# A change to a kernel

A Trainium2 kernel in raw Bass. Each change is traced through the code before it is run; then its result is given, and at the end why.

## The inputs

From the reference program:

~~~python
kernel_name = 'mk_prb_d1_jaxref_r8_dca872'
_drawn_inputs = setup_inputs
def setup_inputs(seed: int=0):
    np.random.seed(seed)
    _w = jnp.asarray
    def _L0_attn_setup():
        import jax, jax.numpy as jnp
        import numpy as np
        EMB = 128
        HEADS = 16
        HEAD_SIZE = EMB // HEADS
        B, T = (2, 256)
        key = jax.random.key(seed)
        k1, k2, k3 = jax.random.split(key, 3)
        x = jax.random.normal(k1, (B, T, EMB), dtype=jnp.float32)
        w_qkv = jax.random.normal(k2, (EMB, 3 * EMB), dtype=jnp.float32) * EMB ** (-0.5)
        w_proj = jax.random.normal(k3, (EMB, EMB), dtype=jnp.float32) * EMB ** (-0.5)
        b_proj = jnp.zeros((EMB,), dtype=jnp.float32)
        return {'x': x, 'w_qkv': w_qkv, 'w_proj': w_proj, 'b_proj': b_proj}
    _L0_attn_in = _L0_attn_setup()
    def _L0_ffn_setup():
        import jax, jax.numpy as jnp
        import numpy as np
        HIDDEN = 128
        INTER = 512
        N_EXPERTS = 8
        TOP_K = 2
        INIT_STD = 0.02
        key = jax.random.key(seed)
        ks = jax.random.split(key, 6)
        x = jax.random.normal(ks[0], (2, 128, HIDDEN), dtype=jnp.float32)
        Wg = jax.random.normal(ks[1], (N_EXPERTS, HIDDEN), dtype=jnp.float32) * INIT_STD
        W1 = jax.random.normal(ks[2], (N_EXPERTS, HIDDEN, INTER), dtype=jnp.float32) * INIT_STD
        b1 = jnp.zeros((N_EXPERTS, INTER), dtype=jnp.float32)
        W2 = jax.random.normal(ks[3], (N_EXPERTS, INTER, HIDDEN), dtype=jnp.float32) * INIT_STD
        b2 = jnp.zeros((N_EXPERTS, HIDDEN), dtype=jnp.float32)
        return {'x': x, 'Wg': Wg, 'W1': W1, 'b1': b1, 'W2': W2, 'b2': b2}
    _L0_ffn_in = _L0_ffn_setup()
    _d = {'L0_attn_x': _L0_attn_in['x'], 'L0_attn_w_qkv': _L0_attn_in['w_qkv'], 'L0_attn_w_proj': _L0_attn_in['w_proj'], 'L0_attn_b_proj': _L0_attn_in['b_proj'], 'L0_ffn_Wg': _L0_ffn_in['Wg'], 'L0_ffn_W1': _L0_ffn_in['W1'], 'L0_ffn_b1': _L0_ffn_in['b1'], 'L0_ffn_W2': _L0_ffn_in['W2'], 'L0_ffn_b2': _L0_ffn_in['b2']}
    _x0 = _d['L0_attn_x']
    _d['L0_attn_x'] = jax.random.normal(jax.random.fold_in(jax.random.key(seed), 1), (4, 1024, 128), dtype=_x0.dtype)
    del _x0
    return _d
def setup_inputs(seed=0):
    import zlib
    import numpy as np
    out = dict(_drawn_inputs(seed))
    spreads = {'L0_attn_b_proj': (0.0, 0.1), 'L0_ffn_b1': (0.0, 0.483), 'L0_ffn_b2': (0.0, 0.1)}
    factors = {}
    for name, (base, spread) in spreads.items():
        noise = np.random.default_rng([zlib.crc32(name.encode()), seed]).standard_normal(out[name].shape)
        drawn = base * np.exp(spread * noise) if base else spread * noise
        out[name] = jnp.asarray(drawn.astype(out[name].dtype))
    for name, factor in factors.items():
        out[name] = (out[name] * factor).astype(out[name].dtype)
    return out
~~~

## The kernel

This version passes the check below. Parts that the changes do not touch are left out, as marked.

~~~python
from contextlib import ExitStack
import concourse.bass as bass
import numpy as np
from concourse import mybir
F32 = mybir.dt.float32
F32R = mybir.dt.float32r
I32 = mybir.dt.int32
ACT = mybir.ActivationFunctionType
ALU = mybir.AluOpType
AX = mybir.AxisListType
B, T, C = 4, 1024, 128
TOK = B * T
P = 128
NT = TOK // P
TPB = T // P
H, D = 16, 8
HG = 4
G4 = H // HG
UNITS = B * G4
E, I = 8, 512
CH = I // P
W = 512
# ... lines 23 to 25 left out
MASKED = -1.0e30
BK = 256
# ... lines 28 to 35 stand in the diff
K_ID, K_MASK, K_U, K_ONE = 0, P, 2 * P, 3 * P
K_RANK = 4 * P
# ... lines 38 to 44 stand in the diff
DIAG = [s for s, (c, j, q, n) in enumerate(SUB) if q == P * j]
MAXES = [(i, 0, P * (i + 1), True, 0) for i in range(4)] + \
# ... lines 47 to 58 stand in the diff
    parts += [("relay", n) for n in range(2)] + [("clear",), ("fetch",), ("relay", 2)]
    parts += [("norm", 1), ("xt", 2), ("stats", 2), ("xt", 3), ("vg", 0), ("norm", 2), ("stats", 3), ("xt", 4), ("vg", 1),
# ... lines 61 to 70 left out
    parts = []
# ... lines 72 to 74 left out
def unit_parts(n):
    parts, f, nf = [], GROUP_OF.get(n), GROUP_OF.get(n + 1)
# ... lines 77 to 80 left out
    def take(count):
        group, todo[:] = todo[:count], todo[count:]
        return group
# ... lines 84 to 89 left out
    def late_values():
        if n > 0:
            parts.extend([("values", n - 1, NS - 1), ("evacuate", n - 1, 1)])
    if n >= 1 and n + 2 < UNITS:
        parts.append(("relay", n + 2))
# ... lines 95 to 108 stand in the diff
        if n == 0:
            count = 8 if s < 4 else 6
        group = take(count)
        if not any(x[0] in full_array for x in parts[here:]):
# ... lines 113 to 120 left out
        if s == 0 and n > 0:
            parts.append(("rows", n, 1))
        if s == 3 and n == 0:
            parts.append(("rows", 0, 1))
        if s == 7 and n + 1 < UNITS:
# ... lines 126 to 135 stand in the diff
            parts.append(("columns", n // G4 - 1, 1))
        if s == 6:
            parts.append(("turn", n, 0))
# ... lines 139 to 148 left out
        if nf is not None and s == 7:
            parts.append(("load_rows", nf))
            if nf == 0:
                parts.extend([("reload",), ("load_up", 0), ("load_down", 0)])
        if nf is not None and s in (10, 11):
            parts.append(("rows_in", nf, s - 10))
        if n < 2:
# ... lines 156 to 166 stand in the diff
    return parts
def schedule():
    parts = setup_parts()
    for n in range(UNITS):
        parts += unit_parts(n)
# ... lines 172 to 178 stand in the diff
         "project": "D", "rows_in": "D", "down": "D"}
AUX = [x for x in SCHED if x[0] in FREES]
AUXI = {x: i for i, x in enumerate(AUX)}
NEXT_AUX = {x: next((y for y in SCHED[i:] if y[0] in FREES), None) for i, x in enumerate(SCHED) if x[0] == "warm"}
WARM = 3
D_AFTER = {x: sum(FREES[y[0]] == "D" for y in AUX[:i + 1]) for i, x in enumerate(AUX)}
A_AFTER = {x: sum(FREES[y[0]] == "A" for y in AUX[:i + 1]) for i, x in enumerate(AUX)}
PAIRS = [x for x in SCHED if x[0] in ("scores", "hidden")]
PAIRI = {x: i for i, x in enumerate(PAIRS)}
# ... lines 188 to 202 left out
def wait(eng, sem, value):
    if value > 0:
        eng.wait_ge(sem, value)
def bcast(ap, n):
    return ap.unsqueeze(len(ap.shape)).to_broadcast([*ap.shape, n])
def mid(ap, n):
    return ap.unsqueeze(1).to_broadcast([ap.shape[0], n, ap.shape[1]])
def layer_kernel(nc, x, w_qkv, w_proj, b_proj, Wg, W1, b1, W2, b2, consts, out):
    ctx = ExitStack()
    with ctx:
        def sb(name, shape, dt=F32):
            return ctx.enter_context(nc.sbuf_tensor(name, shape, dt))
        def sem(name):
            return ctx.enter_context(nc.semaphore(name))
        cst = sb("cst", [P, CONSTS])
        ident, cmask = cst[:, K_ID:K_ID + P], cst[:, K_MASK:K_MASK + P]
# ... lines 219 to 238 stand in the diff
        mneg, mT = sb("mneg", [P, HG, D, 4]), sb("mT", [P, P])
        junk = sb("junk", [P, 3, P])
        ot, rden = sb("ot", [P, 2, W]), sb("rden", [P, 4, HG])
        attn, attnT = sb("attn", [P, TPB, G4, HG, D]), sb("attnT", [P, T])
        hid = sb("hid", [P, GB, CH, BK])
# ... lines 244 to 255 stand in the diff
        tmp = probs[:, :, :, :].rearrange("p a b w -> p (a b w)")
        def gtile(i):
            return tmp[:, i * NT * E:(i + 1) * NT * E].rearrange("p (t e) -> p t e", e=E)
        logits, eq, first1, rest, first2, slotv, ebc = (gtile(i) for i in range(7))
        scan = [tmp[:, 2048 + 512 * i:2048 + 8 * 52 + 512 * i].rearrange("p (t e) -> p t e", e=E) for i in range(2)]
        tmp2 = tmp[:, 3072:4096]
        top1, top2, c1, c2, dlt, ex, den, pos = (tmp2[:, 32 * i:32 * i + 32] for i in range(8))
        cnt8, cnts, nb, cumex, cuminc, basep = (tmp2[:, 256 + 16 * i:256 + 16 * i + 8] for i in range(6))
# ... lines 264 to 278 stand in the diff
        c_loaded, s_loaded, w_loaded = sem("c_loaded"), sem("s_loaded"), sem("w_loaded")
        w1_loaded, p_loaded, b_stored, xs_zero = sem("w1_loaded"), sem("p_loaded"), sem("b_stored"), sem("xs_zero")
        chain, small_zero, smallT_ready, smallT_done = sem("chain"), sem("small_zero"), sem("smallT_ready"), sem("smallT_done")
        pchain, mv_ready, rstd_ready, xn_ready = sem("pchain"), sem("mv_ready"), sem("rstd_ready"), sem("xn_ready")
        wall_ready, wh_done, wl_done = sem("wall_ready"), sem("wh_done"), sem("wl_done")
        w1h_done, w1l_done, w1_stored = sem("w1h_done"), sem("w1l_done"), sem("w1_stored")
        zeroed = sem("zeroed")
        cnt_ready, dlt_ready, ex_ready, slots_ready = sem("cnt_ready"), sem("dlt_ready"), sem("ex_ready"), sem("slots_ready")
        scattered, reloaded, based, gathered = sem("scattered"), [sem(f"reloaded{b}") for b in range(B)], sem("based"), [sem(f"gathered{b}") for b in range(B)]
        relayed = [sem(f"relayed{i}") for i in range(3)]
        aux_ready, aux_d, aux_a, high_done = sem("aux_ready"), sem("aux_d"), sem("aux_a"), sem("high_done")
        sc_ready, sc_done, sel_done, pv_done, ot_evac = sem("sc_ready"), sem("sc_done"), sem("sel_done"), sem("pv_done"), sem("ot_evac")
        mrow_done, negh_done, mneg_ready = sem("mrow_done"), sem("negh_done"), sem("mneg_ready")
# ... lines 292 to 298 stand in the diff
            return aux[AUXI[part] % 3]
        def pair(part):
            return sc[PAIRI[part] % 2]
        @block.sync
        def _(sp):
            for b in range(B):
                sp.dma_start(xn[:, TPB * b:TPB * b + TPB, :], x_v[:, b]).then_inc(x_loaded[b], 16)
                if b == 0:
                    sp.dma_start(wall[:, 0:C], w_qkv[:, C:2 * C]).then_inc(w_loaded, 16)
                    sp.dma_start(wall[:, C:2 * C], w_qkv[:, 0:C]).then_inc(w_loaded, 16)
                    sp.dma_start(wall[:, 2 * C:3 * C], w_qkv[:, 2 * C:3 * C]).then_inc(w_loaded, 16)
# ... lines 310 to 312 left out
            sp.dma_start(b_scr[:, :, 0:CH].rearrange("e p c -> p e c"),
                         b1T.rearrange("p (e c) -> p e c", c=CH)).then_inc(b_stored, 16)
            sp.dma_start(b_scr[:, :, CH:CH + C], b2.unsqueeze(1).to_broadcast([E, P, C])).then_inc(b_stored, 16)
            experts = {}
            for part in SCHED:
                what = part[0]
                if what == "relay":
                    n = part[1]
                    i, rows = n % 3, slice(32 * (n % G4), 32 * (n % G4) + 32)
                    if n < 3:
                        sp.wait_ge(zeroed, 9)
                    else:
                        sp.wait_ge(sc_ready, both(PAIRI, n - 3, NS - 1))
                    if n % G4 == 0:
                        sp.wait_ge(aux_d, D_AFTER["qk", n // G4, 1, 1])
                    for r in range(3):
                        sp.dma_start(kT[i][r:P:4, :].bitcast(F32), (kqh, kql, kqh)[r][rows, 0, :].bitcast(F32)) \
                            .then_inc(relayed[i], 16)
                        sp.dma_start(qT[i][r:P:4, :].bitcast(F32), (kqh, kqh, kql)[r][rows, 1, :].bitcast(F32)) \
                            .then_inc(relayed[i], 16)
                    sp.dma_start(qT[i][3:P:4, :].bitcast(F32), mid(zero[0:32, :], T // P)).then_inc(relayed[i], 16)
# ... lines 334 to 341 stand in the diff
                    sp.dma_start(qT[n % 3][3:P:4, W * c:W * c + W].bitcast(F32), mT[:, :].bitcast(F32)) \
                        .then_inc(rows_set[c], 16)
# ... lines 344 to 348 left out
                elif what == "reload":
                    sp.wait_ge(scattered, 16 * TOPK * NT)
                    for b in range(B):
# ... lines 352 to 396 stand in the diff
                        sp.wait_ge(comb2_done, b + 1)
                    else:
                        sp.wait_ge(aux_d, D_AFTER["project", b, 1])
                    sp.dma_start(out_v[:, b], res[:, TPB * b:TPB * b + TPB, :]).then_inc(stored, 16)
            sp.wait_ge(stored, 16 * B)
        @block.gpsimd
# ... lines 403 to 412 stand in the diff
                    i = part[1]
                    t = slice(TPB * i, TPB * i + TPB)
# ... lines 415 to 432 left out
                elif what == "scatter":
                    t, k = part[1:]
# ... lines 435 to 444 stand in the diff
                    block_ = probs[:, s % 2, 2 * half:2 * half + 2, 0:P]
                    nc.gpsimd.affine_select(out=block_, in_=block_, compare_op=ALU.is_ge, fill=0.0, base=0,
                                            pattern=[[0, 2], [1, P]], channel_multiplier=-1).then_inc(sel_done, 1)
                elif what == "load_up":
                    f = part[1]
                    if f <= B:
                        b = f - 1
                        if b >= 0:
                            pool.wait_ge(reloaded[b], 16)
                            if b == 0:
                                pool.wait_ge(p_loaded, 32)
# ... lines 456 to 471 stand in the diff
            act.wait_ge(small_zero, 1)
            act.dma_start(small[0:32, :], b1.rearrange("e (c p) -> (e c) p", p=P)).then_inc(s_loaded, 16)
            act.dma_start(small[64:72, :], Wg).then_inc(s_loaded, 16)
            for part in SCHED:
# ... lines 476 to 479 left out
                elif what == "xt":
                    r = part[1]
                    act.wait_ge(aux_ready, AUXI[part] + 1)
                    nc.scalar.copy(xh[:, W * r:W * r + W], bank(part)[:, :]).then_inc(high_done, 1)
                elif what == "qk":
                    b, j, c = part[1:]
                    act.wait_ge(aux_ready, AUXI[part] + 1)
# ... lines 487 to 489 left out
                elif what == "vg":
                    tiles = VG_TILES[part[1]]
# ... lines 492 to 509 left out
                elif what == "rows":
                    act.wait_ge(aux_ready, AUXI[part] + 1)
                    i = ROWS[part]
                    for c in range(2):
                        before = sum(1 for x, k in ROWS.items() if k < i and x[2] == c)
                        wait(act, rows_set[c], 16 * before)
                    nc.scalar.copy(mT[:, :].bitcast(F32R), bank(part)[:, 0:P]).then_inc(aux_a, 1)
                elif what == "scores":
                    n, s, half = part[1:]
                    cols = SUB[s][3]
                    if (n, s) == (0, 0):
                        act.wait_ge(slots_ready, 1)
                    act.wait_ge(sc_ready, PAIRI[part] + 1)
                    if s >= 2:
                        act.wait_ge(pv_done, VALS["values", n, s - 2] + 1)
                    elif n > 0:
                        act.wait_ge(pv_done, VALS["values", n - 1, NS - 2 + s] + 1)
                    nc.scalar.activation(probs[:, s % 2, 2 * half:2 * half + 2, 0:cols], pair(part)[:, :, 0:cols],
                                         ACT.Exp).then_inc(sc_done, 1)
# ... lines 529 to 543 stand in the diff
                    act.wait_ge(pv_done, VALS["values", n, 3 if c == 0 else NS - 1] + 1)
                    if ("turn", n - 1, c) in TURNS:
                        act.wait_ge(aux_ready, AUXI["turn", n - 1, c] + 1)
# ... lines 547 to 557 stand in the diff
                    act.wait_ge(aux_ready, AUXI[part] + 1)
                    nc.scalar.copy(attnT[:, W * c:W * c + W], bank(part)[:, :]).then_inc(aux_a, 1)
        @block.tensor
        def _(pe):
            def aux_free(part):
                i = AUXI[part] - 3
                if i >= 0:
                    if FREES[AUX[i][0]] == "D":
                        pe.wait_ge(aux_d, D_AFTER[AUX[i]])
# ... lines 567 to 579 left out
            for part in SCHED:
# ... lines 581 to 583 left out
                if what == "xt":
                    r = part[1]
                    pe.wait_ge(xn_ready, r + 1)
                    for t in range(4):
                        last_ = nc.tensor.transpose(bank(part)[:, P * t:P * t + P], xn[:, 4 * r + t, :], ident)
# ... lines 589 to 597 left out
                elif what == "vg":
                    for i, t in enumerate(VG_TILES[part[1]]):
# ... lines 600 to 603 left out
                        last_ = split_tokens(dst, tok)
# ... lines 605 to 633 left out
                elif what == "values":
                    n, s = part[1:]
                    c, j, q, cols = SUB[s]
# ... lines 637 to 642 left out
                    for h in range(HG):
                        at = H * VD * (TPB * (n // G4) + j) + VD * (HG * (n % G4) + h)
                        last_ = nc.tensor.matmul(ov[32 * h:32 * h + 32, W - cols:W], v[:, at:at + 32],
# ... lines 646 to 654 left out
                elif what == "turn":
                    n, c = part[1:]
                    pe.wait_ge(ot_evac, EVAC["evacuate", n, c] + 1)
                    for t in range(4):
                        last_ = nc.tensor.transpose(bank(part)[:, P * t:P * t + P], ot[:, c, P * t:P * t + P], ident)
                    last_.then_inc(aux_ready, 1)
                elif what == "columns":
                    b, c = part[1:]
                    pe.wait_ge(aux_d, D_AFTER["turn", G4 * b + G4 - 1, c])
                    for t in range(4):
                        last_ = nc.tensor.transpose(bank(part)[:, P * t:P * t + P],
                                                    attn[:, 4 * c + t].rearrange("p g h d -> p (g h d)"), ident)
                    last_.then_inc(aux_ready, 1)
                elif what == "project":
                    b, c = part[1:]
                    pe.wait_ge(aux_a, A_AFTER["columns", b, c])
                    if PROJ[part] == 0:
                        pe.wait_ge(p_loaded, 32)
                    for t in range(4):
                        tok = slice(W * c + P * t, W * c + P * t + P)
                        last_ = nc.tensor.matmul(bank(part)[:, P * t:P * t + P], attnT[:, tok], wp[:, :],
                                                 start=True, stop=True)
                    last_.then_inc(aux_ready, 1)
# ... lines 678 to 704 stand in the diff
            links = [0]
            def link(ins):
# ... lines 707 to 715 left out
            def top_two():
# ... lines 717 to 726 left out
                nc.vector.reduce_sum(cnt8, sel.rearrange("p t e -> p e t"), axis=AX.X).then_inc(cnt_ready, 1)
            def slots():
                dve.wait_ge(aux_d, D_AFTER["prefix",])
# ... lines 730 to 737 left out
                for i, d in enumerate((1, 2, 4, 8, 16)):
                    src, dst = scan[i % 2], scan[1 - i % 2]
                    link(nc.vector.tensor_tensor(dst[:, 16:16 + NT, :], src[:, 16:16 + NT, :],
                                                 src[:, 16 - d:16 - d + NT, :], ALU.add))
                link(nc.vector.tensor_tensor(slotv, scan[1][:, 16:16 + NT, :], mid(basep, NT), ALU.add))
                for k, first in enumerate((first1, first2)):
# ... lines 744 to 750 stand in the diff
                link(nc.vector.tensor_copy(eb[:, :], ebf))
                dve.wait_ge(ex_ready, 1)
# ... lines 753 to 755 left out
            def low_part(part, dst, high, cols):
                dve.wait_ge(high_done, HIGH[part] + 1)
                nc.vector.tensor_tensor(dst, bank(part)[:, 0:cols], high.bitcast(F32), ALU.subtract).then_inc(aux_d, 1)
            def negated_maxima(n, c):
                i = 2 * n + c
                dve.wait_ge(aux_d, LAST_MAX[n, c])
                wait(dve, aux_ready, AUXI["rows", n, 0] + 1 if c else (AUXI["rows", n - 1, 1] + 1 if n else 0))
                nc.vector.reduce_max(mrow[:, :, :], maxes[:, 4 * c:4 * c + 4].rearrange("p t s h -> p t h s"),
                                     axis=AX.X).then_inc(mrow_done, 1)
# ... lines 765 to 772 left out
            for part in SCHED:
                what = part[0]
                if what == "stats":
                    i = part[1]
                    dve.wait_ge(x_loaded[i], 16)
                    for t in range(TPB * i, TPB * i + TPB):
                        last_ = nc.vector.bn_stats(stats[:, t, :], xn[:, t, :])
                    link(last_)
                    for t in range(TPB * i, TPB * i + TPB):
                        last_ = nc.vector.bn_aggr(meanvar[:, t, :], stats[:, t, :])
# ... lines 783 to 803 left out
                elif what == "qk":
                    b, j, c = part[1:]
                    cols = slice(W * c, W * c + W)
                    low_part(part, kql[:, j, cols], kqh[:, j, cols], W)
                elif what == "max":
                    n, m = part[1:]
                    s, h = divmod(m, HG)
                    i, _, cols, diagonal, slot = MAXES[s]
# ... lines 812 to 830 left out
                elif what == "turn":
                    n, c = part[1:]
                    src = bank(part)[:, :].rearrange("p (t h r) -> p t h r", h=HG, r=32)
                    dve.wait_ge(aux_ready, AUXI[part] + 1)
                    nc.vector.reciprocal(rden[:, :, :], src[:, :, :, D]).then_inc(rden_done, 1)
                    dve.wait_ge(rden_done, TURNS[part] + 1)
                    nc.vector.tensor_tensor(attn[:, 4 * c:4 * c + 4, n % G4], src[:, :, :, 0:D], bcast(rden[:, :, :], D),
                                            ALU.mult).then_inc(aux_d, 1)
                elif what == "project":
                    b, c = part[1:]
                    dve.wait_ge(aux_ready, AUXI[part] + 1)
                    dve.wait_ge(based, 2 * b + c + 1)
                    if b == B - 1:
                        dve.wait_ge(comb2_done, B)
                    dst = res[:, TPB * b + 4 * c:TPB * b + 4 * c + 4, :]
                    nc.vector.tensor_tensor(dst, bank(part)[:, :].rearrange("p (t c) -> p t c", c=C), dst,
# ... lines 847 to 863 stand in the diff
                        dve.wait_ge(based, 2 * B)
                    for k in range(TOPK):
                        if k == 1:
                            dve.wait_ge(comb1_done, b + 1)
                        for t in range(TPB * b, TPB * b + TPB):
                            last_ = nc.vector.scalar_tensor_tensor(out=res[:, t, :], in0=yg[k][:, t, :],
                                                                   scalar=r12[:, k, t:t + 1], in1=res[:, t, :],
                                                                   op0=ALU.mult, op1=ALU.add)
                        last_.then_inc((comb1_done, comb2_done)[k], 1)
_INS = ["L0_attn_x", "L0_attn_w_qkv", "L0_attn_w_proj", "L0_attn_b_proj", "L0_ffn_Wg", "L0_ffn_W1", "L0_ffn_b1",
        "L0_ffn_W2", "L0_ffn_b2"]
def shape_constants():
    c = np.zeros((P, CONSTS), np.float32)
    c[:, K_ID:K_ID + P] = np.eye(P)
    c[:, K_MASK:K_MASK + P] = np.triu(np.full((P, P), MASKED), 1)
    c[:, K_U:K_U + P] = np.triu(np.ones((P, P)), 1)
    c[:, K_ONE:K_ONE + P] = 1
# ... lines 881 to 887 stand in the diff
    from concourse.bass_utils import run_bass_kernel_spmd
    nc = bacc.Bacc("TRN2", target_bir_lowering=False, num_devices=1)
    arrays, args = {}, []
    for name in _INS:
        a = np.ascontiguousarray(inputs[name])
        arrays[f"in_{name}"] = a
        args.append(nc.dram_tensor(f"in_{name}", a.shape, mybir.dt.from_np(a.dtype), kind="ExternalInput").ap())
    arrays["shape_consts"] = shape_constants()
    args.append(nc.dram_tensor("shape_consts", (P, CONSTS), F32, kind="ExternalInput").ap())
    args.append(nc.dram_tensor("out_0", (B, T, C), F32, kind="ExternalOutput").ap())
# ... lines 898 to 900 left out
~~~

## The check

Each version is built for the chip and then run in the instruction-level simulator with its race detector on. The run must end, and the outputs must be finite and agree with the reference within bounds. A version can fail by a data race, a semaphore race, a deadlock, NaN or inf, wrong values, a read of memory that it has not written, or a refusal by the build. The simulator fills memory that was never written with NaN and refuses most reads of bytes that still belong to an earlier tile.

## Change 1, to the kernel above

~~~diff
--- before.py
+++ after.py
@@ -28,8 +28,10 @@
 TOPK = 2
 NBLK = (TOPK * TOK - E) // BK + E
 GB = 4
-NGRP = (NBLK + GB - 1) // GB
 SLOTS = NBLK * BK
+XW = C + 1
+SPARE = 6
+BACK = TOPK * TOK + SPARE * P
 THR = TOK // BK
 VD = D + 1
 VPAD = 32
@@ -38,7 +40,8 @@
 K_THR = K_RANK + E
 K_LOWER = K_THR + THR
 K_BLK = K_LOWER + E * E
-CONSTS = K_BLK + NGRP * GB
+K_DEST = K_BLK + NBLK
+CONSTS = K_DEST + TOPK * NT + SPARE
 SUB = [(0, j, P * j, W - P * j) for j in range(4)] + [(1, j, W, W) for j in range(4)] + \
       [(1, j, P * j, T - P * j) for j in range(4, TPB)]
 NS = len(SUB)
@@ -47,12 +50,24 @@
         [x for i in range(4, TPB) for x in ((i, 0, W, False, 1), (i, W, P * (i + 1) - W, True, 0))]
 NM = HG * len(MAXES)
 HALF_M = HG * 4
-FFN_UNIT = list(range(3, 3 + NGRP))
+FFN_UNIT = list(range(3, UNITS - 1))
 GROUP_OF = {u: f for f, u in enumerate(FFN_UNIT)}
-GATHER_UNIT = FFN_UNIT[-1] + 1
+NGRP = len(FFN_UNIT)
+FIRST = [NBLK * f // NGRP for f in range(NGRP + 1)]
 VG_TILES = [list(range(t, min(t + 3, NT))) for t in range(0, NT, 3)]
 def blocks_of(f):
-    return range(GB * f, min(GB * f + GB, NBLK))
+    return range(FIRST[f], FIRST[f + 1])
+def uses(f, i):
+    return sum(FIRST[g + 1] - FIRST[g] > i for g in range(f + 1))
+def user_before(f, i):
+    for g in range(f - 1, -1, -1):
+        if FIRST[g + 1] - FIRST[g] > i:
+            return g, FIRST[g] + i
+    return None
+def subs_before(f):
+    return BK // P * FIRST[f]
+def half_of(f, i):
+    return [b for b in blocks_of(f) if (b - FIRST[f]) // 2 == i]
 def setup_parts():
     parts = [("weights",), ("stats", 0), ("stats", 1), ("norm", 0), ("xt", 0), ("xt", 1)]
     parts += [("qk", 0, j, c) for c in range(2) for j in range(2)]
@@ -95,14 +110,15 @@
     if f is not None:
         for b in blocks_of(f):
             parts.append(("hidden", f, b))
-            if b % GB == 1:
+            if b - FIRST[f] == 1:
                 late_values()
-            group = take(3)
+            group = take(12 // len(blocks_of(f)))
             parts.extend(group + after_maxima(group))
         if f + 1 < NGRP:
             parts.append(("load_up", f + 1))
     subs = [(b, u) for b in blocks_of(f) for u in range(BK // P)] if f is not None else []
-    full_array = ("rows_in", "turn", "columns", "project", "qk", "down")
+    full_array = ("rows_in", "turn", "columns", "project", "qk", "down", "hidden")
+    step_of = (2, 3, 4, 5, 7, 8) if len(subs) == 6 else range(2, 2 + len(subs))
     here = 0
     for s in range(NS):
         count = -(-len(todo) // (NS - s))
@@ -126,10 +142,10 @@
             parts.append(("rows", n + 1, 0))
         if s == 1 and n > 0:
             parts.append(("turn", n - 1, 1))
-        if 2 <= s < 2 + len(subs):
-            parts.append(("down", f) + subs[s - 2])
-            if s - 2 in (3, len(subs) - 1):
-                parts.append(("store_rows", f, int(s - 2 > 3)))
+        if subs and s - 1 in step_of:
+            parts.append(("send", f) + subs[step_of.index(s - 1)])
+        if subs and s in step_of:
+            parts.append(("down", f) + subs[step_of.index(s)])
         if s == 4:
             parts.append(("evacuate", n, 0))
         if s == 3 and n % G4 == 0 and n > 0:
@@ -156,11 +172,10 @@
             i = 4 + 30 * n + (5 * s + 1) // 2
             for x in range(i, 4 + 30 * n + (5 * s + 6) // 2):
                 parts.append(("scatter", x, 0))
-        if n >= GATHER_UNIT:
-            i = 2 * ((n - GATHER_UNIT) * NS + s)
-            parts.extend(("gather",) + divmod(x, TOPK) for x in range(i, min(i + 2, TOPK * NT)))
-        if n == UNITS - 1 and s in (0, 3, 6, 10):
-            b = (0, 3, 6, 10).index(s)
+        if n == UNITS - 1 and s == 0:
+            parts.extend(("fetch_back", b) for b in range(B))
+        if n == UNITS - 1 and s in (4, 6, 8, 10):
+            b = (4, 6, 8, 10).index(s)
             parts.append(("combine", b))
             if b < B - 1:
                 parts.append(("store", b))
@@ -172,7 +187,7 @@
     n = UNITS - 1
     parts += [("values", n, NS - 1), ("evacuate", n, 1), ("turn", n, 1),
               ("columns", B - 1, 1), ("project", B - 1, 1), ("store", B - 1)]
-    scatters = iter([(t, k) for t in range(NT) for k in range(TOPK)])
+    scatters = iter([(t, k) for k in range(TOPK) for t in range(NT)])
     return [("scatter",) + next(scatters) if x[0] == "scatter" else x for x in parts]
 SCHED = schedule()
 FREES = {"xt": "D", "qk": "D", "vg": "A", "max": "D", "prefix": "D", "rows": "A", "turn": "D", "columns": "A",
@@ -219,20 +234,23 @@
         upper, ones = cst[:, K_U:K_U + P], cst[:, K_ONE:K_ONE + P]
         rank8, thr = cst[:, K_RANK:K_RANK + E], cst[:, K_THR:K_THR + THR]
         lower8 = cst[:, K_LOWER:K_LOWER + E * E].rearrange("p (a b) -> p a b", b=E)
-        blk_no = cst[0:1, K_BLK:K_BLK + NGRP * GB]
+        blk_no = cst[0:1, K_BLK:K_BLK + NBLK]
+        dest = [cst[:, K_DEST + NT * k:K_DEST + NT * k + NT] for k in range(TOPK)]
+        spare = cst[:, K_DEST + TOPK * NT:K_DEST + TOPK * NT + SPARE]
         wall = sb("wall", [P, 3 * C + E])
         wh, wl = sb("wh", [P, 3 * C + E], F32R), sb("wl", [P, 3 * C + E], F32R)
         wp, bp = sb("wp", [P, C]), sb("bp", [P, C])
         small, smallT = sb("small", [P, P]), sb("smallT", [P, 72])
         b1T, wgT = smallT[:, 0:32], smallT[:, 64:72]
-        xn = sb("xn", [P, NT, C])
+        xrow = sb("xrow", [P, NT, XW])
+        xn = xrow[:, :, 0:C]
         xh, xl = sb("xh", [P, TOK], F32R), sb("xl", [P, TOK], F32R)
         stats = sb("stats", [P, NT, 6])
         meanvar, rstd, veps, half_ = sb("meanvar", [P, NT, 2]), sb("rstd", [P, NT]), sb("veps", [P, NT]), sb("half", [P, E])
         kqh, kql = sb("kqh", [P, 2, T], F32R), sb("kql", [P, 2, T], F32R)
         kT = [sb(f"kT{i}", [P, T], F32R) for i in range(3)]
         qT = [sb(f"qT{i}", [P, T], F32R) for i in range(3)]
-        zero = sb("zero", [P, P])
+        zero = sb("zero", [P, C])
         v = sb("v", [P, NT * H * VD + VPAD])
         probs = sb("probs", [P, 2, HG, W])
         maxes, mrow = sb("maxes", [P, TPB, 3, HG]), sb("mrow", [P, 4, HG])
@@ -244,12 +262,13 @@
         w1b = [sb(f"w1b{i}", [P, 2, I], F32R) for i in range(GB)]
         w2b = [sb(f"w2b{i}", [P, CH, C]) for i in range(GB)]
         bias = [sb(f"bias{i}", [P, CH + C]) for i in range(GB)]
-        xsin = sb("xsin", [P, 2 * GB, C])
+        xsin, back = sb("xsin", [P, 2 * GB, XW]), sb("back", [P, 2, 2 * GB], I32)
         xsh, xsl = sb("xsh", [P, GB * BK], F32R), sb("xsl", [P, GB * BK], F32R)
         ysb = sb("ysb", [P, 2 * GB, C])
         r12 = sb("r12", [P, TOPK, NT])
-        posi, eb = sb("posi", [P, TOPK, NT], I32), sb("eb", [1, NGRP * GB], I32)
+        posi, eb = sb("posi", [P, TOPK, NT], I32), sb("eb", [1, NBLK], I32)
         w1_in = hid[:, :, :, :].rearrange("p a b c -> p (a b c)").rearrange("p (e i) -> p e i", i=I)
+        zrow = ysb[:, :, :].rearrange("p a c -> p (a c)")[:, 0:SPARE * XW].rearrange("p (v c) -> p v c", c=XW)
         res = xn
         yg = [xh[:, :].bitcast(F32).rearrange("p (t c) -> p t c", c=C),
               xl[:, :].bitcast(F32).rearrange("p (t c) -> p t c", c=C)]
@@ -264,15 +283,15 @@
         cnts = tmp2[:, 384:400]
         nbc = tmp2[:, 400:528].rearrange("p (e j) -> p e j", j=THR)
         ctmp = tmp2[:, 528:592].rearrange("p (a b) -> p a b", b=E)
-        ebf = tmp2[0:1, 592:592 + NGRP * GB]
-        ebc = tmp2[0:1, 640:640 + NGRP * GB * E].rearrange("p (b e) -> p b e", e=E)
+        ebf = tmp2[0:1, 592:592 + NBLK]
+        ebc = tmp2[0:1, 640:640 + NBLK * E].rearrange("p (b e) -> p b e", e=E)
         sc = [ctx.enter_context(nc.psum_tensor(f"sc{i}", [P, 2, W], F32)) for i in range(2)]
         aux = [ctx.enter_context(nc.psum_tensor(f"aux{i}", [P, W], F32)) for i in range(3)]
         ov = ctx.enter_context(nc.psum_tensor("ov", [P, W], F32))
         w1_scr = nc.dram_tensor("w1_scr", [E, P, 2 * I], F32, kind="Internal").ap()
         b_scr = nc.dram_tensor("b_scr", [E, P, CH + C], F32, kind="Internal").ap()
-        xs = nc.dram_tensor("xs", [SLOTS, C], F32, kind="Internal").ap()
-        ys = nc.dram_tensor("ys", [SLOTS, C], F32, kind="Internal").ap()
+        xs = nc.dram_tensor("xs", [SLOTS, XW], F32, kind="Internal").ap()
+        ys = nc.dram_tensor("ys", [BACK, C], F32, kind="Internal").ap()
         x_v = x.rearrange("b (t p) c -> p b t c", p=P)
         out_v = out.rearrange("b (t p) c -> p b t c", p=P)
         x_loaded = [sem(f"x_loaded{i}") for i in range(B)]
@@ -292,7 +311,8 @@
         rows_set = [sem(f"rows_set{i}") for i in range(2)]
         rden_done = sem("rden_done")
         rows_loaded, up_loaded = sem("rows_loaded"), [sem(f"up_loaded{i}") for i in range(GB)]
-        down_loaded, ys_stored = [sem(f"down_loaded{i}") for i in range(GB)], [sem(f"ys_stored{i}") for i in range(2)]
+        down_loaded = [sem(f"down_loaded{i}") for i in range(GB)]
+        dest_set, back_ready, returned = sem("dest_set"), sem("back_ready"), sem("returned")
         comb1_done, comb2_done, stored = sem("comb1_done"), sem("comb2_done"), sem("stored")
         block = ctx.enter_context(nc.Block())
         def bank(part):
@@ -334,8 +354,10 @@
                 elif what == "fetch":
                     sp.dma_start(w1_in, W1.rearrange("e h i -> h e i")).then_inc(w1_loaded, 16)
                 elif what == "clear":
-                    sp.dma_start(xs.rearrange("(t p) c -> p t c", p=P), mid(zero[:, :], NBLK * BK // P)) \
-                        .then_inc(xs_zero, 16)
+                    sp.wait_ge(dest_set, 2)
+                    tiles = xs.rearrange("(g v p) c -> v p g c", p=P, v=SPARE)
+                    for i in range(SPARE):
+                        sp.dma_start(tiles[i], mid(zrow[:, i, :], SLOTS // P // SPARE)).then_inc(xs_zero, 16)
                 elif what == "rows":
                     n, c = part[1:]
                     sp.wait_ge(aux_a, A_AFTER[part])
@@ -352,45 +374,44 @@
                         sp.dma_start(res[:, TPB * b:TPB * b + TPB, :], x_v[:, b]).then_inc(reloaded[b], 16)
                 elif what == "load_rows":
                     f = part[1]
-                    nb_ = len(blocks_of(f))
                     if f == 0:
                         sp.wait_ge(scattered, 16 * TOPK * NT)
                     else:
                         sp.wait_ge(aux_ready, AUXI["rows_in", f - 1, 1] + 1)
-                    sp.dma_start(xsin[:, 0:2 * nb_, :],
-                                 xs[GB * BK * f:GB * BK * f + BK * nb_].rearrange("(t p) c -> p t c", p=P)) \
+                        sp.wait_ge(back_ready, f)
+                    sp.dma_start(xsin[:, 0:2 * len(blocks_of(f)), :],
+                                 xs[BK * FIRST[f]:BK * FIRST[f + 1]].rearrange("(t p) c -> p t c", p=P)) \
                         .then_inc(rows_loaded, 16)
                 elif what == "load_up":
                     f = part[1]
                     if f == 0:
                         sp.wait_ge(slots_ready, 1)
                         sp.wait_ge(w1_stored, 16 * E)
-                    for b in blocks_of(f):
-                        if b >= GB:
-                            sp.wait_ge(sc_ready, PAIRI["hidden", f - 1, b - GB] + 1)
+                    for i, b in enumerate(blocks_of(f)):
+                        if user_before(f, i):
+                            sp.wait_ge(sc_ready, PAIRI[("hidden",) + user_before(f, i)] + 1)
                         experts[b] = sp.value_load(eb[0:1, b:b + 1], min_val=0, max_val=E - 1)
-                        sp.dma_start(w1b[b % GB][:, :, :].bitcast(F32).rearrange("p a i -> p (a i)"),
+                        sp.dma_start(w1b[i][:, :, :].bitcast(F32).rearrange("p a i -> p (a i)"),
                                      w1_scr[bass.ds(experts[b], 1)].rearrange("o p f -> p (o f)")) \
-                            .then_inc(up_loaded[b % GB], 16)
+                            .then_inc(up_loaded[i], 16)
                 elif what == "load_down":
                     f = part[1]
                     if f == 0:
                         sp.wait_ge(b_stored, 32)
-                    for b in blocks_of(f):
-                        if b >= GB:
-                            sp.wait_ge(aux_d, D_AFTER["down", f - 1, b - GB, 1])
-                        sp.dma_start(w2b[b % GB][:, :, :], W2[bass.ds(experts[b], 1)].rearrange("o (c p) h -> p (o c) h", p=P)) \
-                            .then_inc(down_loaded[b % GB], 16)
-                        sp.dma_start(bias[b % GB][:, :], b_scr[bass.ds(experts[b], 1)].rearrange("o p f -> p (o f)")) \
-                            .then_inc(down_loaded[b % GB], 16)
-                elif what == "store_rows":
-                    f, i = part[1:]
-                    mine = [b for b in blocks_of(f) if b % GB // 2 == i]
-                    nb_ = len(mine)
-                    sp.wait_ge(aux_d, D_AFTER["down", f, mine[-1], 1])
-                    row = GB * BK * f + 2 * BK * i
-                    sp.dma_start(ys[row:row + BK * nb_].rearrange("(t p) c -> p t c", p=P),
-                                 ysb[:, GB * i:GB * i + 2 * nb_, :]).then_inc(ys_stored[i], 16)
+                    for i, b in enumerate(blocks_of(f)):
+                        if user_before(f, i):
+                            sp.wait_ge(aux_d, D_AFTER[("down",) + user_before(f, i) + (1,)])
+                        sp.dma_start(w2b[i][:, :, :], W2[bass.ds(experts[b], 1)].rearrange("o (c p) h -> p (o c) h", p=P)) \
+                            .then_inc(down_loaded[i], 16)
+                        sp.dma_start(bias[i][:, :], b_scr[bass.ds(experts[b], 1)].rearrange("o p f -> p (o f)")) \
+                            .then_inc(down_loaded[i], 16)
+                elif what == "fetch_back":
+                    b = part[1]
+                    sp.wait_ge(returned, 16 * subs_before(NGRP))
+                    sp.wait_ge(aux_ready, AUXI["qk", B - 1, 1, 1] + 1)
+                    rows = ys[TOPK * T * b:TOPK * T * (b + 1)].rearrange("(t p k) c -> k p t c", p=P, k=TOPK)
+                    for k in range(TOPK):
+                        sp.dma_start(yg[k][:, TPB * b:TPB * b + TPB, :], rows[k]).then_inc(gathered[b], 16)
                 elif what == "store":
                     b = part[1]
                     if b < B - 1:
@@ -403,10 +424,14 @@
         def _(pool):
             nc.gpsimd.memset(small[:, :], 0.0).then_inc(small_zero, 1)
             nc.gpsimd.memset(half_[:, :], -0.5).then_inc(pchain, 1)
+            nc.gpsimd.memset(zrow[:, :, 0:C], 0.0)
             nc.gpsimd.memset(zero[:, :], 0.0).then_inc(zeroed, 1)
             for i in range(3):
                 nc.gpsimd.memset(kT[i][:, :].bitcast(F32), 1.0).then_inc(zeroed, 1)
             chains = 1
+            pool.wait_ge(c_loaded, 16)
+            nc.gpsimd.tensor_copy(zrow[:, :, C], spare).then_inc(dest_set, 1)
+            nc.gpsimd.tensor_copy(xrow[:, :, C], dest[0]).then_inc(dest_set, 1)
             for part in SCHED:
                 what = part[0]
                 if what == "stats":
@@ -435,10 +460,14 @@
                     if (t, k) == (0, 0):
                         pool.wait_ge(slots_ready, 1)
                         pool.wait_ge(xn_ready, 2 * B)
-                        pool.wait_ge(xs_zero, 16)
+                        pool.wait_ge(xs_zero, 16 * SPARE)
+                    if (t, k) == (0, 1):
+                        pool.wait_ge(scattered, 16 * NT)
+                        nc.gpsimd.tensor_copy(xrow[:, :, C], dest[1]).then_inc(dest_set, 1)
+                        pool.wait_ge(dest_set, 3)
                     nc.gpsimd.indirect_dma_start(
                         out=xs[:, :], out_offset=bass.IndirectOffsetOnAxis(ap=posi[:, k, t:t + 1], axis=0),
-                        in_=xn[:, t, :], in_offset=None).then_inc(scattered, 16)
+                        in_=xrow[:, t, :], in_offset=None).then_inc(scattered, 16)
                 elif what == "scores" and part[2] in DIAG:
                     s, half = part[2:]
                     pool.wait_ge(sc_done, PAIRI[part] + 1)
@@ -456,16 +485,22 @@
                             for c in range(2):
                                 dst = res[:, TPB * b + 4 * c:TPB * b + 4 * c + 4, :]
                                 nc.gpsimd.tensor_tensor(dst, dst, mid(bp[:, :], 4), ALU.add).then_inc(based, 1)
-                elif what == "gather":
-                    t, k = part[1:]
-                    if (t, k) == (0, 0):
-                        for i in range(2):
-                            pool.wait_ge(ys_stored[i], 16 * NGRP)
-                        pool.wait_ge(aux_ready, AUXI["qk", B - 1, 1, 1] + 1)
+                elif what == "rows_in" and part[2] == 1:
+                    f = part[1]
+                    subs = BK // P * len(blocks_of(f))
+                    pool.wait_ge(rows_loaded, 16 * (f + 1))
+                    if f > 1:
+                        pool.wait_ge(returned, 16 * subs_before(f - 1))
+                    nc.gpsimd.tensor_copy(back[:, f % 2, 0:subs], xsin[:, 0:subs, C]).then_inc(back_ready, 1)
+                elif what == "send":
+                    f, b, u = part[1:]
+                    i = BK // P * (b - FIRST[f]) + u
+                    pool.wait_ge(back_ready, f + 1)
+                    pool.wait_ge(aux_d, D_AFTER["down", f, b, u])
+                    wait(pool, returned, 16 * (BK // P * b + u + 1 - SPARE))
                     nc.gpsimd.indirect_dma_start(
-                        out=yg[k][:, t, :], out_offset=None, in_=ys[:, :],
-                        in_offset=bass.IndirectOffsetOnAxis(ap=posi[:, k, t:t + 1], axis=0)) \
-                        .then_inc(gathered[t // TPB], 16)
+                        out=ys[:, :], out_offset=bass.IndirectOffsetOnAxis(ap=back[:, f % 2, i:i + 1], axis=0),
+                        in_=ysb[:, i, :], in_offset=None).then_inc(returned, 16)
         @block.scalar
         def _(act):
             act.dma_start(cst[:, :], consts).then_inc(c_loaded, 16)
@@ -529,15 +564,16 @@
                 elif what == "hidden":
                     f, b = part[1:]
                     act.wait_ge(sc_ready, PAIRI[part] + 1)
-                    act.wait_ge(down_loaded[b % GB], 32 * (f + 1))
-                    if f == 0:
+                    i = b - FIRST[f]
+                    act.wait_ge(down_loaded[i], 32 * uses(f, i))
+                    if user_before(f, i):
+                        act.wait_ge(aux_ready, AUXI[("down",) + user_before(f, i) + (1,)] + 1)
+                    else:
                         act.wait_ge(w1l_done, E)
-                    else:
-                        act.wait_ge(aux_ready, AUXI["down", f - 1, b - GB, 1] + 1)
                     for ch in range(CH):
-                        last_ = nc.scalar.activation(hid[:, b % GB, ch, :],
+                        last_ = nc.scalar.activation(hid[:, i, ch, :],
                                                      pair(part)[:, ch // 2, BK * (ch % 2):BK * (ch % 2) + BK],
-                                                     ACT.Gelu, bias=bias[b % GB][:, ch:ch + 1])
+                                                     ACT.Gelu, bias=bias[i][:, ch:ch + 1])
                     last_.then_inc(sc_done, 1)
                 elif what == "evacuate":
                     n, c = part[1:]
@@ -547,11 +583,10 @@
                     nc.scalar.copy(ot[:, c, :], ov[:, :]).then_inc(ot_evac, 1)
                 elif what == "rows_in":
                     f, i = part[1:]
-                    cols = P * 2 * len([b for b in blocks_of(f) if b % GB // 2 == i])
+                    cols = BK * len(half_of(f, i))
                     act.wait_ge(aux_ready, AUXI[part] + 1)
                     if f > 0:
-                        last = max(b for b in blocks_of(f - 1) if b % GB // 2 == i)
-                        act.wait_ge(sc_ready, PAIRI["hidden", f - 1, last] + 1)
+                        act.wait_ge(sc_ready, PAIRI["hidden", f - 1, half_of(f - 1, i)[-1]] + 1)
                     nc.scalar.copy(xsh[:, W * i:W * i + cols], bank(part)[:, 0:cols]).then_inc(high_done, 1)
                 elif what == "columns":
                     b, c = part[1:]
@@ -678,27 +713,29 @@
                 elif what == "rows_in":
                     f, i = part[1:]
                     pe.wait_ge(rows_loaded, 16 * (f + 1))
-                    for t in range(2 * len([b for b in blocks_of(f) if b % GB // 2 == i])):
-                        last_ = nc.tensor.transpose(bank(part)[:, P * t:P * t + P], xsin[:, GB * i + t, :], ident)
+                    for t in range(BK // P * len(half_of(f, i))):
+                        last_ = nc.tensor.transpose(bank(part)[:, P * t:P * t + P], xsin[:, GB * i + t, 0:C], ident)
                     last_.then_inc(aux_ready, 1)
                 elif what == "hidden":
                     f, b = part[1:]
                     wait(pe, sc_done, PAIRI[part] - 1)
-                    pe.wait_ge(up_loaded[b % GB], 16 * (f + 1))
-                    pe.wait_ge(aux_d, D_AFTER["rows_in", f, b % GB // 2])
-                    cols = slice(BK * (b % GB), BK * (b % GB) + BK)
+                    i = b - FIRST[f]
+                    pe.wait_ge(up_loaded[i], 16 * uses(f, i))
+                    pe.wait_ge(aux_d, D_AFTER["rows_in", f, i // 2])
+                    cols = slice(BK * i, BK * i + BK)
                     for ch in range(CH):
                         last_ = split_product(pair(part)[:, ch // 2, BK * (ch % 2):BK * (ch % 2) + BK],
-                                              w1b[b % GB][:, 0, P * ch:P * ch + P], w1b[b % GB][:, 1, P * ch:P * ch + P],
+                                              w1b[i][:, 0, P * ch:P * ch + P], w1b[i][:, 1, P * ch:P * ch + P],
                                               xsh[:, cols], xsl[:, cols])
                     last_.then_inc(sc_ready, 1)
                 elif what == "down":
                     f, b, u = part[1:]
                     pe.wait_ge(sc_done, PAIRI["hidden", f, b] + 1)
-                    pe.wait_ge(down_loaded[b % GB], 32 * (f + 1))
+                    i = b - FIRST[f]
+                    pe.wait_ge(down_loaded[i], 32 * uses(f, i))
                     for ch in range(CH):
-                        last_ = nc.tensor.matmul(bank(part)[:, 0:C], hid[:, b % GB, ch, P * u:P * u + P],
-                                                 w2b[b % GB][:, ch, :], start=(ch == 0), stop=(ch == CH - 1))
+                        last_ = nc.tensor.matmul(bank(part)[:, 0:C], hid[:, i, ch, P * u:P * u + P],
+                                                 w2b[i][:, ch, :], start=(ch == 0), stop=(ch == CH - 1))
                     last_.then_inc(aux_ready, 1)
         @block.vector
         def _(dve):
@@ -744,7 +781,7 @@
                     link(nc.vector.tensor_tensor(eq, first, slotv, ALU.mult))
                     link(nc.vector.reduce_sum(pos, eq, axis=AX.X))
                     link(nc.vector.tensor_copy(posi[:, k, :], pos))
-                n_ = NGRP * GB
+                n_ = NBLK
                 link(nc.vector.tensor_tensor(ebc, bcast(blk_no, E), mid(cuminc[0:1, :], n_), ALU.is_ge))
                 link(nc.vector.reduce_sum(ebf, ebc, axis=AX.X))
                 link(nc.vector.tensor_scalar(ebf, ebf, float(E - 1), None, ALU.min))
@@ -847,17 +884,19 @@
                                             ALU.add).then_inc(aux_d, 1)
                 elif what == "rows_in":
                     f, i = part[1:]
-                    cols = P * 2 * len([b for b in blocks_of(f) if b % GB // 2 == i])
+                    cols = BK * len(half_of(f, i))
                     low_part(part, xsl[:, W * i:W * i + cols], xsh[:, W * i:W * i + cols], cols)
                 elif what == "down":
                     f, b, u = part[1:]
+                    i = b - FIRST[f]
                     dve.wait_ge(aux_ready, AUXI[part] + 1)
-                    wait(dve, ys_stored[b % GB // 2], 16 * f)
-                    nc.vector.tensor_tensor(ysb[:, 2 * (b % GB) + u, :], bank(part)[:, 0:C], bias[b % GB][:, CH:CH + C],
+                    if i == 0 and u == 0:
+                        wait(dve, returned, 16 * subs_before(f))
+                    nc.vector.tensor_tensor(ysb[:, BK // P * i + u, :], bank(part)[:, 0:C], bias[i][:, CH:CH + C],
                                             ALU.add).then_inc(aux_d, 1)
                 elif what == "combine":
                     b = part[1]
-                    dve.wait_ge(gathered[b], 16 * TOPK * TPB)
+                    dve.wait_ge(gathered[b], 16 * TOPK)
                     if b < B - 1:
                         dve.wait_ge(aux_d, D_AFTER["project", b, 1])
                     else:
@@ -881,7 +920,10 @@
     c[:, K_RANK:K_RANK + E] = np.arange(E, 0, -1)
     c[:, K_THR:K_THR + THR] = BK * np.arange(THR)
     c[:, K_LOWER:K_LOWER + E * E] = np.tril(np.ones((E, E)), -1).reshape(-1)
-    c[:, K_BLK:K_BLK + NGRP * GB] = np.arange(NGRP * GB)
+    c[:, K_BLK:K_BLK + NBLK] = np.arange(NBLK)
+    for k in range(TOPK):
+        c[:, K_DEST + NT * k:K_DEST + NT * k + NT] = TOPK * (P * np.arange(NT)[None, :] + np.arange(P)[:, None]) + k
+    c[:, K_DEST + TOPK * NT:] = TOPK * TOK + P * np.arange(SPARE)[None, :] + np.arange(P)[:, None]
     return c
 def kernel(**inputs):
     import concourse.bacc as bacc
~~~

### Trace

1. Hunks in order.
   - Constants: `XW`=129, `SPARE`=6, `BACK`, `K_DEST`, larger `CONSTS`.
   - Grouping: `FFN_UNIT`, `FIRST`, `uses`, `user_before`, `half_of`.
   - Schedule: takes per hidden, `step_of`, `send` after `down`, `fetch_back`, combine steps, scatters with k outermost.
   - Buffers: `xrow` with `xn` as a slice, `xsin` 129 wide, `back`, `eb`, `zrow` over `ysb`, `ebf`/`ebc`, `xs`, `ys`.
   - Semaphores: `ys_stored` out; `dest_set`, `back_ready`, `returned` in.
   - SP: six clears, `load_rows`, `load_up`, `load_down`, `fetch_back`; `store_rows` gone.
   - Pool: row fill, destination column, `back` copy, scatter to `ys`; gathers gone.
   - ACT, PE, DVE: slot `i` replaces `b % GB`, waits use `uses`; `combine` waits 32.
   - Host: destination constants.

2. Sizes. `NBLK` = 8184//256 + 8 = 39, `SLOTS` = 9984 = 78 tiles = 6*13, so the clear divides evenly. `FFN_UNIT` = 3..14, `NGRP` = 12, `FIRST` = 0,3,6,9,13,16,19,22,26,29,32,35,39. Groups hold 3 or 4 blocks, never above `GB`. `K_BLK`=600, `K_DEST`=639, `CONSTS`=709; the final host slice is 6 wide. `ebf` spans 592..631 and `ebc` 640..952, within 1024 words.

3. Does it still fit? In bytes: cst 2836, three weight arrays 4704, wp/bp 1024, small/smallT 800, xrow 16512, xh/xl 32768, statistics and half 1312, kqh/kql 16384, kT/qT 24576, zero 512, v 18560, probs 16384, maxes/mrow 448, mneg/mT 1024, junk 1536, ot/rden 4160, attn/attnT 8192, hid 16384, w1b 16384, w2b 8192, bias 2112, xsin/back 4192, xsh/xsl 8192, ysb 4096, r12/posi/eb 668. The sum is 211952. The Trainium skill's SBUF page leaves about 208 KiB, 212992 bytes. About 1 KiB remains.

4. Clear rows. `zrow` needs 774 of `ysb`'s 1024 words. The memset of columns 0..127 carries no increment, but it precedes the `dest_set` copies on Pool. Each Q7 core takes its instructions in order, and a later completion needs all eight cores, so `sp.wait_ge(dest_set, 2)` covers it. `spare` comes after `pool.wait_ge(c_loaded, 16)`. Row 768g+128v+p receives 8192+128v+p. The Pool wait of 16*6 = 96 on `xs_zero` is complete.

5. Could DVE overwrite `ysb` under those clears? Down 0 follows hidden 0, rows_in 0, `rows_loaded`, then `scattered` 1024, whose scatters follow `xs_zero` 96. The chain holds.

6. Destination column. First scatter reads `xrow[:, t, C]` with no direct Pool wait on `dest_set`. Its `xs_zero` wait passes through SP's `dest_set` 2, so both copies are complete. At (0,1), exactly 32 scatters are issued and 512 is their full count; only then is `dest[1]` copied, followed by `dest_set` 3. Other engines touch columns 0..127, disjoint bytes. Values are 2*(128t+p)+k, matching the token in `xn[:, t]`. They stay below 8960, exact in fp32 and in the conversion to I32.

7. Slot counters. Group 3 has i=3: `uses(3,3)`=1, `up_loaded[3]` 16, `down_loaded[3]` 32. Group 7 gives 2, group 11 gives 3. For i<3, uses is f+1. `user_before(7,3)` = (3, 12), block 12 in slot 3. Loads wait for that hidden and that down. First use of `hid` slot 3 falls to the else branch with `w1l_done` E. No count is off.

8. rows_in. A three-block group gives halves of 2 and 1 blocks, 512 and 256 columns. A later four-block group writes the columns of slot 3, last read by an older hidden; waiting for the newer hidden of f-1 on in-order PE covers it. PE reads `xsin[..., 0:C]`, tiles 4..7 for i=1, all loaded that time.

9. `back`. The Pool copy waits `rows_loaded` 16(f+1). Reusing parity f%2 requires group f-2's sends complete: 16*`subs_before(f-1)`, which is through f-2. This was already established by DVE before down f-1 at a moment when exactly those sends existed. `load_rows` f waits `back_ready` f and PE's transposes before overwriting `xsin`. The sends wait `back_ready` f+1.

10. Schedule for sends. Six subs: downs at 2,3,4,5,7,8, sends at 3,4,5,6,8,9. Eight subs: downs 2..9, sends 3..10. The rows_in copy is at step 11, after all of them. Each send waits for its own down's `aux_d`. DVE at i=0,u=0 waits for all earlier sends; group f's cannot yet be issued, so this is a full count. No cycle appears. The placement of `load_down` beyond group 0 is left out.

11. Colliding spare rows. Tiles t and t+6 share destinations. Send t waits 16*(t-5). In six-tile groups this never exceeds the already completed earlier groups. In group 3 (tiles 18..25), send 24 waits 16*19 = 304 while 18..23 may be in flight, and send 25 waits 320. Can increments from 19..23 fill in for 18? The Trainium skill's DMA page warns that two DMAs in flight sharing a semaphore can meet a partial count that way, so the chip gives no guarantee. Tile 18's send was issued about six schedule steps earlier, on the same Pool queue, and only discarded rows would collide. Whether the detector credits same-queue increments in order is not settled by the printed lines. This is a possible semaphore race.

12. Reading back. All 78 sends give 1248, the full `returned`. `ys` rows 0..8191 are each written by a real slot. `(t p k) c -> k p t c` matches 2*token+k. The `qk` wait precedes overwriting `xh`/`xl`. `gathered[b]` gets 2*16 = 32, as combine expects. At unit 15 step 0 `fetch_back` blocks SP only on work of unit 14 and earlier units. Unfilled slots hold zeros, so their hidden rows stay finite.

13. Weighing. Layout, counters and buffer reuse close. The riskiest new access is the write of `ys` spare rows by sends six tiles apart, held by `wait(pool, returned, 16 * (BK // P * b + u + 1 - SPARE))`, which binds only in four-block groups with widely spaced sends. The forecast is a pass, with a semaphore race as the leading alternative.

Verdict before the run: it passes the check (chance of passing: 69 in 100).

### Result

The version failed with a semaphore race.

~~~text
SemaphoreRace: Pool (I-1988) waits for semaphore $169 returned >= 304, which can be met by Pool (I-1945) (incremented it to 304) and also by Pool (I-1979) (incremented it to 384): on hardware the wait may pass after either.
~~~

## Trying a fix

Step 11 found this: I-1988 is send 24's wait for 304, I-1945 is send 18, and I-1979 is send 23, still possibly in flight at 384. From the seventh send of a group, the wait must count every earlier send, which also covers send 25.

~~~diff
--- before.py
+++ after.py
@@ -498,5 +498,6 @@
                     pool.wait_ge(back_ready, f + 1)
                     pool.wait_ge(aux_d, D_AFTER["down", f, b, u])
-                    wait(pool, returned, 16 * (BK // P * b + u + 1 - SPARE))
+                    if i >= SPARE:
+                        pool.wait_ge(returned, 16 * (BK // P * b + u))
                     nc.gpsimd.indirect_dma_start(
                         out=ys[:, :], out_offset=bass.IndirectOffsetOnAxis(ap=back[:, f % 2, i:i + 1], axis=0),
~~~

Send 24 now waits for 384 and send 25 for 400, every increment issued so far, so no later one can fill in. The first six sends of a group use distinct spare rows, and DVE's wait before the group's first down orders them after earlier groups. Each new wait rests only on issued DMAs, so no cycle arises. The main risk is a hidden fault in later groups or in the final fetch; a pass is likely. Chance of passing: 86 in 100.

The patched version passed the check.

The run confirms that full counts at sends 24 and 25, and in the other four-block groups, satisfy the check; it was not run on a chip. This cures the fault but orders more than needed: send 24 no longer overlaps sends 19 to 23. So "the wait must count every earlier send" is too wide: it is tied to the single semaphore and to the seventh send's wait being the first on `returned` among the group's sends. One semaphore per spare tile, with every increment of `returned` and every wait on it split to match, would keep that overlap.

## Why change 1 failed

When all increments of a semaphore are equal, a wait for at least a count not yet proven complete tolerates an uncounted increment only if that increment is ordered after the wait, or after the increments counted. That rule decides here because sends 19 to 23 are ordered after neither. Before the change, `ys_stored[i]` had DVE's `16 * f` wait between one group's store and the next, so each count was full.

On a chip the wait could pass early too. Yet tiles 18 and 24 share only spare rows, from 8192 up, while `fetch_back` reads rows 0 to 8191, so the output should not change (not run).

The trace in hindsight. Step 11 reached the fault, then left open "Whether the detector credits same-queue increments in order is not settled by the printed lines", and step 13 forecast a pass. Two grounds leaned that way: the send six schedule steps earlier on the same Pool queue, and the discarded rows. Neither orders completion: within one ring a later write is not ordered after an earlier one, and nothing is ordered across engines. The harmless destination bears on a chip's output, not on a check that lists a semaphore race as its own failure. Step 13 is false where it says that the counters close and that the spare-row writes are held by the wait on `returned`: send 24's wait can pass while send 18 is still in flight.

Comparing three numbers would have decided it before the run: 304 awaited, 288 proven by DVE before group 3, and 384 issued. Step 11's finding that six-tile groups are safe is right: their last tile waits for exactly what DVE already proved, and the patched version relies on that by giving the first six sends of a group no wait on `returned`. Step 9 holds as well, since the sends in flight at the `back` copy's wait are ordered, through `aux_d`, after DVE's earlier full-count wait.

To carry over. When increments of one semaphore can be in flight together, compare each wait's threshold with the increments that may already be issued and with those already proven complete. With equal increments and a threshold that counts whole ones, a threshold strictly between the two is a semaphore race unless every uncounted increment is ordered after the wait or after all the counted ones. That all DMAs come from one queue, or that only discarded rows collide, does not change this.
